# Reordering the sync queue's output stores, x reloads and context loads at the hand-over from batch 0 to batch 1

A Trainium2 kernel in raw Bass, reviewed for correctness before it was run.

## The reference

~~~python
import numpy as np
import jax
import jax.numpy as jnp
def _softmax(x, axis=-1):
    return jax.nn.softmax(x, axis=axis)
def _gelu(x):
    return jax.nn.gelu(x, approximate=True)
def _silu(x):
    return jax.nn.silu(x)
def _sigmoid(x):
    return jax.nn.sigmoid(x)
def _layernorm(x, axis=-1, eps=1e-05):
    m = jnp.mean(x, axis=axis, keepdims=True)
    v = jnp.var(x, axis=axis, keepdims=True)
    return (x - m) / jnp.sqrt(v + eps)
def _scatter_add(tgt, idx, src, axis=0):
    return tgt.at[idx].add(src)
def _segment_sum(src, seg, n):
    return jax.ops.segment_sum(src, seg, n)
kernel_name = 'mk_flamingo_gated_d1_seqx_r2_639a69'
def setup_inputs(seed: int=0):
    np.random.seed(seed)
    _w = jnp.asarray
    def _rec_inputs():
        import jax
        import jax.numpy as jnp
        _rk = jax.random.key(seed)
        x = -0.000125 + 0.9999 * jax.random.normal(jax.random.fold_in(_rk, 1), (2, 1024, 2048), jnp.float32)
        _lenS = 1024 - jax.random.randint(jax.random.fold_in(_rk, 7), (2,), 0, max(1, 1024 // 4) + 1, jnp.int32)
        _lenS2 = 2048 - jax.random.randint(jax.random.fold_in(_rk, 8), (2,), 0, max(1, 2048 // 4) + 1, jnp.int32)
        _ctx_4096P = jax.random.normal(jax.random.fold_in(_rk, 11), (2, 16, 2048), jnp.float32)
        _ctx_4096c = jax.random.dirichlet(jax.random.fold_in(_rk, 511), 0.3 * jnp.ones((16,), jnp.float32), (2, 2048))
        _ctx_4096t = jnp.einsum('bsk,bkd->bsd', _ctx_4096c, _ctx_4096P)
        _ctx_4096t = _ctx_4096t * jax.lax.rsqrt(jnp.mean(jnp.square(_ctx_4096t)) + 1e-12) * 0.953939
        ctx_4096 = -5.72187e-05 + 0.999849 * (_ctx_4096t + 0.3 * jax.random.normal(jax.random.fold_in(_rk, 611), (2, 2048, 2048), jnp.float32))
        _g = jax.random.normal(jax.random.fold_in(_rk, 9001), (2, 1), jnp.float32)
        _g = jnp.sign(_g) * jnp.maximum(jnp.abs(_g), 1.0) + (_g == 0) * 1.0
        g_xattn = _g[0]
        g_ffn = _g[1]
        return (x, ctx_4096, g_xattn, g_ffn)
    x, ctx_4096, g_xattn, g_ffn = _rec_inputs()
    def _L0_xattn_setup():
        import jax, jax.numpy as jnp
        import numpy as np
        QMIN = 0.0
        QMAX = 255.0
        def fake_quant(x, scale, zp):
            s = scale.reshape(())
            z = zp.reshape(())
            q = jnp.clip(jnp.round(x / s + z), QMIN, QMAX)
            return (q - z) * s
        key = jax.random.key(seed)
        k1, k2 = jax.random.split(key)
        B, M, K, N = (4, 1024, 2048, 2048)
        x1 = jax.random.normal(k1, (B, M, K), dtype=jnp.float32)
        x2 = jax.random.normal(k2, (B, K, N), dtype=jnp.float32)
        x1_scale = jnp.full((1,), 8.0 / 255.0, dtype=jnp.float32)
        x1_zp = jnp.full((1,), 128.0, dtype=jnp.float32)
        x2_scale = jnp.full((1,), 8.0 / 255.0, dtype=jnp.float32)
        x2_zp = jnp.full((1,), 128.0, dtype=jnp.float32)
        return {'x1': x1, 'x2': x2, 'x1_scale': x1_scale, 'x1_zp': x1_zp, 'x2_scale': x2_scale, 'x2_zp': x2_zp}
    _L0_xattn_all = _L0_xattn_setup()
    _L0_xattn_in = {k: v for k, v in _L0_xattn_all.items() if k in ('x1_scale', 'x1_zp', 'x2_scale', 'x2_zp')}
    del _L0_xattn_all
    def _L0_ffn_setup():
        import jax, jax.numpy as jnp
        import numpy as np
        EPS = 1e-05
        QN, QP = (-128.0, 127.0)
        key = jax.random.key(seed)
        kx, kw = jax.random.split(key)
        x = jax.random.normal(kx, (4, 1024, 2048), dtype=jnp.float32)
        weight = jax.random.normal(kw, (2048, 2048), dtype=jnp.float32)
        return {'x': x, 'weight': weight}
    _L0_ffn_all = _L0_ffn_setup()
    _L0_ffn_in = {k: v for k, v in _L0_ffn_all.items() if k in ('weight',)}
    del _L0_ffn_all
    return {'x': x, 'ctx_4096': ctx_4096, 'g_xattn': g_xattn, 'g_ffn': g_ffn, 'L0_xattn_x1_scale': _L0_xattn_in['x1_scale'], 'L0_xattn_x1_zp': _L0_xattn_in['x1_zp'], 'L0_xattn_x2_scale': _L0_xattn_in['x2_scale'], 'L0_xattn_x2_zp': _L0_xattn_in['x2_zp'], 'L0_ffn_weight': _L0_ffn_in['weight']}
def reference(x, ctx_4096, g_xattn, g_ffn, L0_xattn_x1_scale, L0_xattn_x1_zp, L0_xattn_x2_scale, L0_xattn_x2_zp, L0_ffn_weight):
    import jax
    import jax.numpy as jnp
    def _L0_xattn_ref(x1, x2, x1_scale, x1_zp, x2_scale, x2_zp):
        import jax, jax.numpy as jnp
        import numpy as np
        QMIN = 0.0
        QMAX = 255.0
        def fake_quant(x, scale, zp):
            s = scale.reshape(())
            z = zp.reshape(())
            q = jnp.clip(jnp.round(x / s + z), QMIN, QMAX)
            return (q - z) * s
        q1 = fake_quant(x1, x1_scale, x1_zp)
        q2 = fake_quant(x2, x2_scale, x2_zp)
        return jnp.matmul(q1, q2)
    def _L0_ffn_ref(x, weight):
        import jax, jax.numpy as jnp
        import numpy as np
        EPS = 1e-05
        QN, QP = (-128.0, 127.0)
        s = QP / jnp.clip(jnp.max(jnp.abs(x), axis=-1, keepdims=True), 1e-05, None)
        q = jnp.clip(jnp.round(x * s), QN, QP)
        xq = q / s
        scale_w = 1.0 / jnp.clip(jnp.mean(jnp.abs(weight)), EPS, None)
        tw = jnp.clip(jnp.round(weight * scale_w), -1.0, 1.0)
        out = jnp.einsum('bsi,oi->bso', xq, tw) / scale_w
        return out
    x = x + jnp.tanh(g_xattn[0]) * _L0_xattn_ref(_layernorm(x, axis=-1), ctx_4096, L0_xattn_x1_scale, L0_xattn_x1_zp, L0_xattn_x2_scale, L0_xattn_x2_zp)
    x = x + jnp.tanh(g_ffn[0]) * _L0_ffn_ref(_layernorm(x, axis=-1), L0_ffn_weight)
    return x
_drawn_inputs = setup_inputs
def setup_inputs(seed=0):
    import zlib
    import numpy as np
    out = dict(_drawn_inputs(seed))
    spreads = {}
    factors = {}
    for name, (base, spread) in spreads.items():
        noise = np.random.default_rng([zlib.crc32(name.encode()), seed]).standard_normal(out[name].shape)
        drawn = base * np.exp(spread * noise) if base else spread * noise
        out[name] = jnp.asarray(drawn.astype(out[name].dtype))
    for name, factor in factors.items():
        out[name] = (out[name] * factor).astype(out[name].dtype)
    return out
~~~

## The kernel before

This version passed the check below.

~~~python
import concourse.bass as bass
from concourse import mybir
from contextlib import ExitStack
def flamingo_gated_block(nc, x, ctx, g_xattn, g_ffn, s1, z1, s2, z2, weight, out):
    f32, bf16 = mybir.dt.float32, mybir.dt.bfloat16
    i8, i16, i32 = mybir.dt.int8, mybir.dt.int16, mybir.dt.int32
    ALU, ACT, AX = mybir.AluOpType, mybir.ActivationFunctionType, mybir.AxisListType
    P = 128
    B, S, D = x.shape
    M = S // P
    K = D // P
    NC = 512
    C = D // NC
    U = C * M
    KP = 2
    PIECES = K // KP
    PW = KP * NC
    NB = 4
    WT = D // P
    TP = 3
    HELD = WT // 2
    TPC = NC // P
    EPS, FLOOR, QP = 1e-5, 1e-5, 127.0
    assert K == WT and M == 2 * NB and K * P == D and ctx.shape == (B, D, D)
    def unit(b, ffn, c, m):
        return (2 * b + ffn) * U + (c // 2) * 2 * M + (m // NB) * 2 * NB + (c % 2) * NB + m % NB
    UPPER = C * PIECES
    AGAIN = UPPER + 2 * HELD
    LATER = AGAIN + 2 * HELD
    def ctx_item(piece):
        return piece if piece < UPPER else LATER + piece - UPPER
    def turn_ln1(b, m):
        return m if b == 0 else 4 * M + m
    def turn_ln2(b, m):
        if b == 1:
            return 5 * M + m
        return M + m if m < 2 else M + TPC + m if m < NB else 2 * M + m
    def turn_w(t):
        return M + 2 + t if t < TPC else M + NB + t if t < HELD else 2 * M + t
    def times(n):
        return sum(1 for i in range(n % TP, n + 1, TP) if not turn_w(HELD) <= i <= turn_w(WT - 1))
    def turned(n):
        return 16 * (n // 2 + 1)
    def again_item(t, half):
        return AGAIN + 2 * (t - HELD) + half
    LN1_OPS, LN2_OPS, PEAK_OPS = 8, 6, 6
    x_t = x.rearrange("b (m p) d -> (b m) p d", p=P)
    out_t = out.rearrange("b (m p) d -> (b m) p d", p=P)
    ctx_t = ctx.rearrange("b (g p i) n -> b g p i n", p=P, i=KP)
    w_t = weight.rearrange("(t p) i -> t p i", p=P)
    es = ExitStack()
    with es:
        def sb(name, shape, dt):
            return es.enter_context(nc.sbuf_tensor(name, shape, dt))
        def sem(name):
            return es.enter_context(nc.semaphore(name))
        h = sb("h", [P, M, D], f32)
        lhs = sb("lhs", [P, M, K, P], bf16)
        q2 = sb("q2", [P, 2, K, NC], bf16)
        tw = sb("tw", [P, C, K, NC], bf16)
        w_held = tw[:, :, :, :].rearrange("p c k n -> p (c k n)").bitcast(f32)
        ring = sb("ring", [P, NB, PW], f32)
        ctx_i8 = sb("ctx_i8", [P, NB, PW], i8)
        tile_i8 = sb("tile_i8", [P, TP, D], i8)
        turned_i8 = sb("turned_i8", [P, 2, D // 2], i16)
        smalls = sb("smalls", [P, 360], f32)
        taken = [0]
        def small(*shape):
            n = shape[0] * (shape[1] if len(shape) > 1 else 1)
            taken[0] += n
            ap = smalls[:, taken[0] - n:taken[0]]
            return ap.rearrange("p (a n) -> p a n", n=shape[1]) if len(shape) > 1 else ap
        raw = small(6)
        th = small(2)
        dz = small(2)
        inv_s = small(2)
        two_inv = small(1)
        gain1 = small(1)
        gate2 = small(1)
        minus_dz = small(2)
        rest = small(2, 2)
        parts = small(3).bitcast(bf16).rearrange("p (i z) -> p i z", z=2)
        odd = small(2)
        odd_sum = small(1)
        odd_zero = small(1).bitcast(i32)
        stats = small(M, 6 * C)
        a1, b1 = small(M), small(M)
        a2, b2 = small(M), small(M)
        half_amax = small(M)
        gain2 = small(M)
        mv, ve, sd, rs, tsd = ([small(2 if i == 0 else 1) for _ in range(2)] for i in range(5))
        hr1 = small(1)
        hr2, nb2 = small(M), small(M)
        amax = small(2)
        inv_amax = small(1)
        w_part = small(2 * HELD + HELD)
        w_sum = small(1)
        w_all = small(1)
        w_mean = small(1)
        w_scale = small(1)
        gate_w = small(1)
        acc = [es.enter_context(nc.psum_tensor(f"acc{i}", [P, NC], f32)) for i in range(NB)]
        spare = es.enter_context(nc.psum_tensor("spare", [P, D], f32))
        gates_in = sem("gates_in")
        quant_in = sem("quant_in")
        x0_in = [sem(f"x0_in{c}") for c in range(C)]
        x_in = [sem(f"x_in{j}") for j in range(NB)]
        ring_in = [sem(f"ring_in{j}") for j in range(NB)]
        held_in = [sem(f"held_in{t}") for t in range(HELD)]
        ring_used = [sem(f"ring_used{j}") for j in range(NB)]
        consts = sem("consts")
        zero_parts = sem("zero_parts")
        tanh_done = sem("tanh_done")
        ctx_ready = sem("ctx_ready")
        ln1 = sem("ln1")
        ln2 = sem("ln2")
        row_done = sem("row_done")
        sqrt1 = sem("sqrt1")
        sqrt2 = sem("sqrt2")
        peak = sem("peak")
        half_ln = sem("half_ln")
        i8_ready = [sem(f"i8_ready{j}") for j in range(TP)]
        turn_done = [sem(f"turn_done{j}") for j in range(2)]
        lhs_x = sem("lhs_x")
        lhs_h = sem("lhs_h")
        tw_ready = sem("tw_ready")
        held_abs = sem("held_abs")
        w_steps = sem("w_steps")
        w_all_done = sem("w_all_done")
        acc_done = sem("acc_done")
        acc_free = sem("acc_free")
        gain2_done = sem("gain2_done")
        stored = [sem(f"stored{j}") for j in range(NB)]
        block = es.enter_context(nc.Block())
        def flat(ap):
            return ap.rearrange("p a n -> p (a n)")
        def converted(n):
            for b in range(B):
                for m in range(M):
                    if n == turn_ln1(b, m):
                        return lhs_x, b * M + m + 1
                    if n == turn_ln2(b, m):
                        return lhs_h, b * M + m + 1
            return tw_ready, next(t for t in range(WT) if n == turn_w(t)) + 1
        def pairs_apart(n):
            return turned_i8[:, n % 2, :].bitcast(i8).rearrange("p (g q i) -> p g i q", q=P, i=2)
        def landed(eng, i):
            eng.wait_ge(ring_in[i % NB], 16 * (i // NB + 1))
        def overwritten(eng, t):
            if t % TPC == 0:
                for n in (turn_w(t // 2), turn_w(t // 2 + 1)):
                    eng.wait_ge(i8_ready[n % TP], times(n))
        def turn(eng, n):
            if n in (turn_ln2(0, 0), turn_ln1(1, 0), turn_ln2(1, 0)):
                eng.wait_ge(turn_done[(n - 1) % 2], turned(n - 1))
            if turn_w(HELD) <= n <= turn_w(WT - 1):
                for half in range(2):
                    i = again_item(HELD + n - turn_w(HELD), half)
                    eng.wait_ge(ring_used[i % NB], i // NB + 1)
            else:
                eng.wait_ge(i8_ready[n % TP], times(n))
            if n >= 2:
                eng.wait_ge(*converted(n - 2))
            eng.dma_start_transpose(turned_i8[:, n % 2, :].rearrange("p (g q) -> p g q", q=P),
                                    tile_i8[:, n % TP, :].bitcast(i16)).then_inc(turn_done[n % 2], 16)
        @block.sync
        def _(sp):
            loads = []
            def pace(landing, value, size):
                behind = 0
                for earlier, reached, its_size in reversed(loads):
                    if behind >= 2:
                        sp.wait_ge(earlier, reached)
                        break
                    behind += its_size
                loads.append((landing, value, size))
            def load_x(b, m):
                pace(x_in[m % NB], 32 * (2 * b + m // NB + (m % NB > 0)), 2)
                if m > NB:
                    sp.wait_ge(x_in[m % NB], 32 * (2 * b + 1))
                for cols in (slice(0, PW), slice(PW, D)):
                    sp.dma_start(h[:, m, cols], x_t[b * M + m][:, cols]).then_inc(x_in[m % NB], 16)
            def load_item(i, src):
                pace(ring_in[i % NB], 16 * (i // NB + 1), 1)
                if i >= NB:
                    sp.wait_ge(ring_used[i % NB], i // NB)
                place = ring[:, i % NB, :]
                sp.dma_start(place if len(src.shape) == 2 else place.rearrange("p (k n) -> p k n", k=KP),
                             src).then_inc(ring_in[i % NB], 16)
            def load_ctx(piece):
                b, c, p = piece // (C * PIECES), piece // PIECES % C, piece % PIECES
                load_item(ctx_item(piece), ctx_t[b, p, :, :, c * NC:(c + 1) * NC])
            def load_upper(first, n):
                load_item(first + n, w_t[HELD + n // 2][:, n % 2 * PW:(n % 2 + 1) * PW])
            def load_held(t):
                pace(held_in[t], 32, 2)
                for s in range(0, D, PW):
                    sp.dma_start(w_held[:, t * D + s:t * D + s + PW], w_t[t][:, s:s + PW]).then_inc(held_in[t], 16)
            def store(b, pair, m):
                cols = slice(pair * 2 * NC, (pair + 1) * 2 * NC)
                sp.wait_ge(acc_free, NB + 1 + unit(b, 1, 2 * pair + 1, m))
                sp.dma_start(out_t[b * M + m][:, cols], h[:, m, cols]).then_inc(stored[m % NB], 16)
            for c in range(C):
                sp.dma_start(h[:, 0, c * NC:(c + 1) * NC], x_t[0][:, c * NC:(c + 1) * NC]).then_inc(x0_in[c], 16)
            for n, v in enumerate((g_xattn, g_ffn)):
                sp.dma_start(raw[:, n:n + 1], v.rearrange("(a n) -> a n", a=1).to_broadcast([P, 1])).then_inc(gates_in, 16)
            def load_pieces(first, end):
                for piece in range(first, end):
                    load_ctx(piece)
            load_pieces(0, 2)
            load_x(0, 1)
            load_pieces(2, 5)
            load_x(0, 2)
            load_pieces(5, 8)
            load_x(0, 3)
            load_pieces(8, 12)
            load_x(0, 4)
            load_pieces(12, 16)
            for m in range(NB + 1, M):
                load_x(0, m)
            load_pieces(16, 20)
            for t in range(HELD):
                load_held(t)
            load_pieces(20, 32)
            for n in range(2 * HELD - 1):
                load_upper(UPPER, n)
            turn(sp, turn_ln2(0, 0))
            load_upper(UPPER, 2 * HELD - 1)
            turn(sp, turn_ln2(0, 1))
            for n in range(NB):
                load_upper(AGAIN, n)
            for t in range(TPC):
                turn(sp, turn_w(t))
            for m in range(2, NB):
                turn(sp, turn_ln2(0, m))
            for t in range(TPC, HELD):
                turn(sp, turn_w(t))
            for m in range(NB, M):
                turn(sp, turn_ln2(0, m))
            for t in range(HELD, WT):
                if t + 2 < WT:
                    for half in range(2):
                        load_upper(AGAIN, 2 * (t + 2 - HELD) + half)
                turn(sp, turn_w(t))
                if t % 2:
                    store(0, 0, t // 2 - NB)
            load_pieces(UPPER, UPPER + PIECES)
            for half in range(2):
                for j in range(NB + 1):
                    m = half * NB + j
                    if j < NB:
                        store(0, 1, m)
                    if j:
                        sp.wait_ge(stored[j - 1], 16 * 2 * (1 + half))
                        load_x(1, m - 1)
                if half == 0:
                    load_pieces(UPPER + PIECES, UPPER + 2 * PIECES)
                    for m in range(NB, M):
                        store(0, 0, m)
            load_pieces(UPPER + 2 * PIECES, UPPER + 4 * PIECES)
            for m in range(M):
                turn(sp, turn_ln2(1, m))
            with sp.Fori(0, 2) as pair:
                with sp.Fori(0, 2) as half:
                    for j in range(NB):
                        sp.wait_ge(acc_free, pair * (2 * M) + half * (2 * NB) + (NB + 1 + unit(1, 1, 1, j)))
                        cols = bass.ds(pair * (2 * NC), 2 * NC)
                        sp.dma_start(out_t[bass.ds(half * NB + (M + j), 1), :, cols].rearrange("o p d -> p (o d)"),
                                     flat(h[:, bass.ds(half * NB + j, 1), cols])).then_inc(stored[j], 16)
            for j in range(NB):
                sp.wait_ge(stored[j], 16 * B * 4)
        @block.gpsimd
        def _(pool):
            def quant(n, tile, scale, offset):
                if n >= TP:
                    pool.wait_ge(turn_done[(n - TP) % 2], turned(n - TP))
                nc.gpsimd.tensor_scalar(tile_i8[:, n % TP, :], tile, scale, offset,
                                        ALU.mult, ALU.add).then_inc(i8_ready[n % TP], 1)
            def quant1(b, m):
                pool.wait_ge(ln1, (b * M + m + 1) * LN1_OPS)
                quant(turn_ln1(b, m), h[:, m, :], a1[:, m:m + 1], b1[:, m:m + 1])
            def quant2(b, m):
                pool.wait_ge(peak, (b * M + m + 1) * PEAK_OPS)
                quant(turn_ln2(b, m), h[:, m, :], a2[:, m:m + 1], b2[:, m:m + 1])
            def ctx_quant(piece):
                i = ctx_item(piece)
                landed(pool, i)
                if piece >= NB:
                    pool.wait_ge(ctx_ready, piece - (NB - 1))
                nc.gpsimd.tensor_scalar(ctx_i8[:, piece % NB, :], ring[:, i % NB, :], inv_s[:, 1:2], dz[:, 1:2],
                                        ALU.mult, ALU.add).then_inc(ring_used[i % NB], 1)
            def held_quant(t):
                quant(turn_w(t), w_held[:, t * D:(t + 1) * D], w_scale[:, 0:1], 0.0)
            def again_quant(t):
                n = turn_w(t)
                pool.wait_ge(turn_done[(n - TP) % 2], turned(n - TP))
                for half in range(2):
                    i = again_item(t, half)
                    landed(pool, i)
                    nc.gpsimd.tensor_scalar(tile_i8[:, n % TP, half * PW:(half + 1) * PW], ring[:, i % NB, :],
                                            w_scale[:, 0:1], 0.0, ALU.mult, ALU.add).then_inc(ring_used[i % NB], 1)
            def step(count, ins):
                count[0] += 1
                ins.then_inc(zero_parts, 1)
                pool.wait_ge(zero_parts, count[0])
            pool.wait_ge(consts, 2)
            G, n = nc.gpsimd, [0]
            step(n, G.tensor_scalar(minus_dz[:, :], dz[:, :], -1.0, 0.0, ALU.mult, ALU.add))
            step(n, G.tensor_copy(parts[:, 0, :], minus_dz[:, :]))
            step(n, G.tensor_tensor(rest[:, 0, :], minus_dz[:, :], parts[:, 0, :], ALU.subtract))
            step(n, G.tensor_copy(parts[:, 1, :], rest[:, 0, :]))
            step(n, G.tensor_tensor(rest[:, 1, :], rest[:, 0, :], parts[:, 1, :], ALU.subtract))
            step(n, G.tensor_copy(parts[:, 2, :], rest[:, 1, :]))
            step(n, G.tensor_tensor(odd[:, :], dz[:, :], dz[:, :], ALU.mult))
            step(n, G.tensor_tensor(odd_sum[:, :], odd[:, 0:1], odd[:, 1:2], ALU.add))
            step(n, G.tensor_scalar(odd_zero[:, :], odd_sum[:, :], 0.0, None, ALU.is_gt))
            for m, pieces in enumerate(((1,), (3,), (5, 7), (8, 9))):
                for piece in pieces:
                    ctx_quant(piece)
                quant1(0, m)
            for piece in range(PIECES + 2, 2 * PIECES):
                ctx_quant(piece)
            for m in range(NB, M):
                quant1(0, m)
            for piece in range(2 * PIECES, 4 * PIECES):
                ctx_quant(piece)
            for m in range(2):
                quant2(0, m)
            pool.wait_ge(w_steps, 1)
            nc.gpsimd.partition_all_reduce(w_all[:, :], w_sum[:, :], P, bass.bass_isa.ReduceOp.add).then_inc(w_all_done, 1)
            pool.wait_ge(w_steps, 3)
            for t in range(1, TPC, 2):
                held_quant(t)
            for m in range(2, NB):
                quant2(0, m)
            for t in range(TPC + 1, HELD, 2):
                held_quant(t)
            for m in range(NB, M):
                quant2(0, m)
            for t in range(HELD + 1, WT, 2):
                again_quant(t)
            for half in range(2):
                for piece in range((4 + half) * PIECES, (5 + half) * PIECES):
                    ctx_quant(piece)
                for m in range(half * NB, (half + 1) * NB):
                    quant1(1, m)
            for piece in range(6 * PIECES, 8 * PIECES):
                ctx_quant(piece)
            for m in range(M):
                quant2(1, m)
        @block.scalar
        def _(act):
            for n, v in enumerate((z1, z2, s1, s2)):
                act.dma_start(raw[:, 2 + n:3 + n], v.rearrange("(a n) -> a n", a=1).to_broadcast([P, 1])).then_inc(quant_in, 16)
            act.wait_ge(gates_in, 2 * 16)
            nc.scalar.activation(th[:, :], raw[:, 0:2], ACT.Tanh).then_inc(tanh_done, 1)
            def ctx_quant(piece):
                i = ctx_item(piece)
                landed(act, i)
                if piece >= NB:
                    act.wait_ge(ctx_ready, piece - (NB - 1))
                nc.scalar.activation(ctx_i8[:, piece % NB, :], ring[:, i % NB, :], ACT.Identity,
                                     bias=dz[:, 1:2], scale=inv_s[:, 1:2]).then_inc(ring_used[i % NB], 1)
            def ctx_bf(piece):
                i, chunk, p = ctx_item(piece), piece // PIECES, piece % PIECES
                act.wait_ge(ring_used[i % NB], i // NB + 1)
                if chunk >= 2:
                    act.wait_ge(acc_done, unit((chunk - 2) // C, 0, (chunk - 2) % C, M - 1) + 1)
                nc.scalar.activation(flat(q2[:, chunk % 2, p * KP:(p + 1) * KP, :]), ctx_i8[:, piece % NB, :],
                                     ACT.Copy).then_inc(ctx_ready, 1)
            def ctx_chunk(chunk):
                for p in range(PIECES):
                    ctx_bf(chunk * PIECES + p)
            def deviation1(b, m):
                act.wait_ge(ln1, (b * M + m) * LN1_OPS + 3)
                nc.scalar.activation(sd[0][:, :], ve[0][:, :], ACT.Sqrt).then_inc(sqrt1, 1)
            def deviation2(b, m):
                act.wait_ge(ln2, (b * M + m) * LN2_OPS + 2)
                nc.scalar.activation(sd[1][:, :], ve[1][:, :], ACT.Sqrt).then_inc(sqrt2, 1)
            def halve(b, m):
                t = b * M + m
                act.wait_ge(ln2, (t + 1) * LN2_OPS)
                if t == 0:
                    act.wait_ge(held_abs, HELD)
                for s in range(2):
                    if t:
                        act.wait_ge(peak, (t - 1) * PEAK_OPS + s + 1)
                    cols = slice(s * PW, (s + 1) * PW)
                    nc.scalar.activation(spare[:, cols], h[:, m, cols], ACT.Identity,
                                         bias=nb2[:, m:m + 1], scale=hr2[:, m:m + 1]).then_inc(half_ln, 1)
            def ln_h_bf(b, m):
                n = turn_ln2(b, m)
                act.wait_ge(turn_done[n % 2], turned(n))
                act.wait_ge(acc_done, unit(b, 0, C - 1, m) + 1)
                nc.scalar.activation(lhs[:, m, :, :].rearrange("p (g i) q -> p g i q", i=2), pairs_apart(n),
                                     ACT.Copy).then_inc(lhs_h, 1)
            def upper_sum(*halves):
                for n in halves:
                    i = UPPER + n
                    landed(act, i)
                    place = ring[:, i % NB, :]
                    nc.scalar.activation(place, place, ACT.Abs, accum_out=w_part[:, n:n + 1]).then_inc(ring_used[i % NB], 1)
            def held_sum(t):
                act.wait_ge(held_in[t], 32)
                if t:
                    act.wait_ge(held_abs, t)
                nc.scalar.activation(spare[:, :], w_held[:, t * D:(t + 1) * D], ACT.Abs,
                                     accum_out=w_part[:, 2 * HELD + t:2 * HELD + t + 1]).then_inc(held_abs, 1)
            def held_quant(t):
                n = turn_w(t)
                act.wait_ge(turn_done[(n - TP) % 2], turned(n - TP))
                act.wait_ge(w_steps, 3)
                nc.scalar.activation(tile_i8[:, n % TP, :], w_held[:, t * D:(t + 1) * D], ACT.Identity,
                                     scale=w_scale[:, 0:1]).then_inc(i8_ready[n % TP], 1)
            def again_quant(t):
                n = turn_w(t)
                act.wait_ge(turn_done[(n - TP) % 2], turned(n - TP))
                for half in range(2):
                    i = again_item(t, half)
                    landed(act, i)
                    nc.scalar.activation(tile_i8[:, n % TP, half * PW:(half + 1) * PW], ring[:, i % NB, :], ACT.Identity,
                                         scale=w_scale[:, 0:1]).then_inc(ring_used[i % NB], 1)
            def weight_bf(t):
                c = t // TPC
                overwritten(act, t)
                n = turn_w(t)
                act.wait_ge(turn_done[n % 2], turned(n))
                nc.scalar.activation(tw[:, c, :, t % TPC * P:(t % TPC + 1) * P].rearrange("p (g i) q -> p g i q", i=2),
                                     pairs_apart(n), ACT.Sign).then_inc(tw_ready, 1)
            act.wait_ge(consts, 2)
            ctx_quant(0)
            deviation1(0, 0)
            ctx_bf(0)
            ctx_bf(1)
            ctx_quant(2)
            turn(act, turn_ln1(0, 0))
            ctx_bf(2)
            deviation1(0, 1)
            ctx_bf(3)
            ctx_quant(4)
            ctx_bf(4)
            turn(act, turn_ln1(0, 1))
            ctx_quant(6)
            deviation1(0, 2)
            ctx_bf(5)
            ctx_bf(6)
            ctx_bf(7)
            turn(act, turn_ln1(0, 2))
            ctx_bf(8)
            deviation1(0, 3)
            ctx_bf(9)
            ctx_bf(10)
            turn(act, turn_ln1(0, 3))
            ctx_bf(11)
            deviation1(0, 4)
            for piece in range(12, 16):
                ctx_bf(piece)
            turn(act, turn_ln1(0, NB))
            deviation1(0, NB + 1)
            for m in range(NB + 2, M):
                deviation1(0, m)
                turn(act, turn_ln1(0, m - 1))
            turn(act, turn_ln1(0, M - 1))
            for t in range(HELD - 2):
                held_sum(t)
            ctx_chunk(2)
            for t in range(HELD - 2, HELD):
                held_sum(t)
            ctx_chunk(3)
            upper_sum(*range(6))
            for m in range(NB):
                deviation2(0, m)
                upper_sum(6 + 3 * m)
                halve(0, m)
                upper_sum(*range(7 + 3 * m, min(9 + 3 * m, 2 * HELD)))
            for m in range(2):
                ln_h_bf(0, m)
                held_quant(2 * m)
            for t in range(TPC):
                weight_bf(t)
            held_quant(TPC)
            ln_h_bf(0, 2)
            for m in range(NB, M):
                deviation2(0, m)
                if m == NB:
                    ln_h_bf(0, 3)
                    held_quant(TPC + 2)
                halve(0, m)
            ln_h_bf(0, NB)
            again_quant(HELD)
            for m in range(NB + 1, M):
                ln_h_bf(0, m)
            for t in range(HELD, WT, 2):
                if t + 2 < WT:
                    again_quant(t + 2)
                weight_bf(t)
                weight_bf(t + 1)
            for half in range(2):
                ctx_chunk(4 + half)
                for j in range(NB):
                    m = half * NB + j
                    deviation1(1, m)
                    turn(act, turn_ln1(1, m))
            ctx_chunk(6)
            ctx_chunk(7)
            for m in range(M):
                deviation2(1, m)
                halve(1, m)
                if m >= 2:
                    ln_h_bf(1, m - 2)
            for m in range(M - 2, M):
                ln_h_bf(1, m)
        @block.tensor
        def _(pe):
            pe.wait_ge(zero_parts, 9)
            other_zero = pe.value_load(odd_zero[0:1, 0:1], min_val=0, max_val=1)
            def zero_point_terms(bank, m, cc):
                with pe.Fori(0, K) as k:
                    mk = lhs[:, bass.ds(m, 1), bass.ds(k, 1), :].rearrange("p a b n -> p (a b n)")
                    ck = q2[:, bass.ds(cc, 1), bass.ds(k, 1), :].rearrange("p a b n -> p (a b n)")
                    ones = [[parts[:, i, z:z + 1] for i in range(3)] for z in range(2)]
                    for i in range(3):
                        nc.tensor.matmul(bank, ones[0][i].to_broadcast([P, P]), ck, start=False, stop=False)
                        nc.tensor.matmul(bank, mk, ones[1][i].to_broadcast([P, NC]), start=False, stop=False)
                        for o in range(3):
                            nc.tensor.matmul(bank, ones[0][i].to_broadcast([P, P]), ones[1][o].to_broadcast([P, NC]),
                                             start=False, stop=False)
            for b in range(B):
                with pe.Fori(0, 2) as pair, pe.Fori(0, 2) as half, pe.Fori(0, 2) as cc:
                    for j in range(NB):
                        m = half * NB + j
                        pe.wait_ge(lhs_x, half * NB + (b * M + j + 1))
                        pe.wait_ge(acc_free, pair * (2 * M) + half * (2 * NB) + cc * NB + (unit(b, 0, 0, j) + 1))
                        for k in range(K):
                            if j == 0 and k % KP == 0:
                                pe.wait_ge(ctx_ready, pair * (2 * PIECES) + cc * PIECES + (b * C * PIECES + k // KP + 1))
                            if k == K - 1:
                                with pe.If(other_zero != 0):
                                    zero_point_terms(acc[j][:, :], m, cc)
                            done = nc.tensor.matmul(acc[j][:, :], flat(lhs[:, bass.ds(m, 1), k, :]), flat(q2[:, bass.ds(cc, 1), k, :]),
                                                    start=(k == 0), stop=(k == K - 1))
                        done.then_inc(acc_done, 1)
                with pe.Fori(0, 2) as pair, pe.Fori(0, 2) as half, pe.Fori(0, 2) as cc:
                    for j in range(NB):
                        m = half * NB + j
                        if b == 0 and j == 0:
                            pe.wait_ge(tw_ready, pair * (2 * TPC) + cc * TPC + TPC)
                        pe.wait_ge(lhs_h, half * NB + (b * M + j + 1))
                        pe.wait_ge(acc_free, pair * (2 * M) + half * (2 * NB) + cc * NB + (unit(b, 1, 0, j) + 1))
                        for k in range(K):
                            done = nc.tensor.matmul(acc[j][:, :], flat(lhs[:, bass.ds(m, 1), k, :]),
                                                    flat(tw[:, bass.ds(pair * 2 + cc, 1), k, :]),
                                                    start=(k == 0), stop=(k == K - 1))
                        done.then_inc(acc_done, 1)
        @block.vector
        def _(dve):
            V = nc.vector
            def step(count, s, ins):
                count[0] += 1
                ins.then_inc(s, 1)
                dve.wait_ge(s, count[0])
            V.memset(gate_w[:, :], 0.0).then_inc(acc_free, NB)
            dve.wait_ge(quant_in, 4 * 16)
            n_const = [0]
            step(n_const, consts, V.tensor_scalar(dz[:, :], raw[:, 2:4], -128.0, None, ALU.add))
            step(n_const, consts, V.reciprocal(inv_s[:, :], raw[:, 4:6]))
            step(n_const, consts, V.tensor_scalar(two_inv[:, :], inv_s[:, 0:1], 2.0, None, ALU.mult))
            def gains():
                dve.wait_ge(tanh_done, 1)
                n = n_const
                step(n, consts, V.tensor_scalar(gain1[:, :], th[:, 0:1], raw[:, 4:5], raw[:, 5:6], ALU.mult, ALU.mult))
                step(n, consts, V.tensor_scalar(gate2[:, :], th[:, 1:2], 2.0 / QP, None, ALU.mult))
            def half_rstd(n, s, i, out, done, count):
                dve.wait_ge(done, count)
                step(n, s, V.reciprocal(rs[i][:, :], sd[i][:, :]))
                step(n, s, V.scalar_tensor_tensor(out=tsd[i][:, :], in0=rs[i][:, :], scalar=ve[i][:, 0:1],
                                                  in1=sd[i][:, :], op0=ALU.mult, op1=ALU.add))
                step(n, s, V.reciprocal(out, tsd[i][:, :]))
            def ln_x_var(b, m):
                if b or m:
                    dve.wait_ge(x_in[m % NB], 32 * (2 * b + m // NB + (1 if m % NB else 0)))
                n = [(b * M + m) * LN1_OPS]
                for c in range(C):
                    if b == m == 0:
                        dve.wait_ge(x0_in[c], 16)
                    last = V.bn_stats(stats[:, m, 6 * c:6 * c + 6], h[:, m, c * NC:(c + 1) * NC])
                step(n, ln1, last)
                step(n, ln1, V.bn_aggr(mv[0][:, :], stats[:, m, :]))
                step(n, ln1, V.tensor_scalar(ve[0][:, :], mv[0][:, 1:2], EPS, None, ALU.add))
            def ln_x_scale(b, m):
                n = [(b * M + m) * LN1_OPS + 3]
                half_rstd(n, ln1, 0, hr1[:, :], sqrt1, b * M + m + 1)
                step(n, ln1, V.tensor_scalar(a1[:, m:m + 1], hr1[:, :], two_inv[:, 0:1], None, ALU.mult))
                step(n, ln1, V.scalar_tensor_tensor(out=b1[:, m:m + 1], in0=mv[0][:, 0:1], scalar=a1[:, m:m + 1], in1=dz[:, 0:1],
                                                    op0=ALU.mult, op1=ALU.subtract, reverse1=True))
            def ln_h_var(b, m):
                n = [(b * M + m) * LN2_OPS]
                dve.wait_ge(row_done, b * M + m + 1)
                step(n, ln2, V.bn_aggr(mv[1][:, :], stats[:, m, :]))
                step(n, ln2, V.tensor_scalar(ve[1][:, :], mv[1][:, 1:2], EPS, None, ALU.add))
            def ln_h_scale(b, m):
                n = [(b * M + m) * LN2_OPS + 2]
                half_rstd(n, ln2, 1, hr2[:, m:m + 1], sqrt2, b * M + m + 1)
                step(n, ln2, V.tensor_scalar(nb2[:, m:m + 1], mv[1][:, 0:1], hr2[:, m:m + 1], -1.0, ALU.mult, ALU.mult))
            def ln_h_max(b, m):
                t = b * M + m
                for s in range(2):
                    dve.wait_ge(half_ln, 2 * t + s + 1)
                    V.tensor_reduce(amax[:, s:s + 1], spare[:, s * PW:(s + 1) * PW], AX.X, ALU.max,
                                    apply_absolute_value=True).then_inc(peak, 1)
            def ln_h_peak(b, m):
                n = [(b * M + m) * PEAK_OPS + 2]
                dve.wait_ge(peak, n[0])
                step(n, peak, V.scalar_tensor_tensor(out=half_amax[:, m:m + 1], in0=amax[:, 0:1], scalar=FLOOR / 2,
                                                     in1=amax[:, 1:2], op0=ALU.max, op1=ALU.max))
                step(n, peak, V.reciprocal(inv_amax[:, :], half_amax[:, m:m + 1]))
                step(n, peak, V.tensor_scalar(a2[:, m:m + 1], hr2[:, m:m + 1], inv_amax[:, 0:1], QP, ALU.mult, ALU.mult))
                step(n, peak, V.tensor_scalar(b2[:, m:m + 1], nb2[:, m:m + 1], inv_amax[:, 0:1], QP, ALU.mult, ALU.mult))
            def ln_x_bf(b, m):
                n = turn_ln1(b, m)
                dve.wait_ge(turn_done[n % 2], turned(n))
                V.tensor_copy(lhs[:, m, :, :].rearrange("p (g i) q -> p g i q", i=2), pairs_apart(n)).then_inc(lhs_x, 1)
            def weight_bf(t):
                c = t // TPC
                overwritten(dve, t)
                n = turn_w(t)
                dve.wait_ge(turn_done[n % 2], turned(n))
                V.tensor_scalar(tw[:, c, :, t % TPC * P:(t % TPC + 1) * P].rearrange("p (g i) q -> p g i q", i=2),
                                pairs_apart(n), 1.0, -1.0, ALU.min, ALU.max).then_inc(tw_ready, 1)
            def add_xattn(b, c, m):
                u = unit(b, 0, c, m)
                hc = h[:, m, c * NC:(c + 1) * NC]
                dve.wait_ge(acc_done, u + 1)
                V.scalar_tensor_tensor(out=hc, in0=acc[m % NB][:, :], scalar=gain1[:, 0:1], in1=hc,
                                       op0=ALU.mult, op1=ALU.add).then_inc(acc_free, 1)
                dve.wait_ge(acc_free, u + NB + 1)
                last = V.bn_stats(stats[:, m, 6 * c:6 * c + 6], hc)
                if c == C - 1:
                    last.then_inc(row_done, 1)
            def add_ffn(b, c, m, u=None):
                if u is None:
                    u, hc, gain = unit(b, 1, c, m), h[:, m, c * NC:(c + 1) * NC], gain2[:, m:m + 1]
                    bank = acc[m % NB]
                    if c == 0:
                        V.tensor_scalar(gain, half_amax[:, m:m + 1], gate_w[:, 0:1], None, ALU.mult).then_inc(gain2_done, 1)
                        dve.wait_ge(gain2_done, b * M + m + 1)
                dve.wait_ge(acc_done, u + 1)
                V.scalar_tensor_tensor(out=hc, in0=bank[:, :], scalar=gain, in1=hc,
                                       op0=ALU.mult, op1=ALU.add).then_inc(acc_free, 1)
            w_n = [0]
            def weight_sum():
                dve.wait_ge(held_abs, HELD)
                for j in range(NB):
                    dve.wait_ge(ring_used[j], AGAIN // NB)
                step(w_n, w_steps, V.tensor_reduce(w_sum[:, :], w_part[:, :], AX.X, ALU.add))
            def weight_scale():
                dve.wait_ge(w_all_done, 1)
                step(w_n, w_steps, V.tensor_scalar(w_mean[:, :], w_all[:, :], 1.0 / (D * D), EPS, ALU.mult, ALU.max))
                step(w_n, w_steps, V.reciprocal(w_scale[:, :], w_mean[:, :]))
                step(w_n, w_steps, V.tensor_scalar(gate_w[:, :], w_mean[:, :], gate2[:, 0:1], None, ALU.mult))
            A, Z = range(NB), range(NB, M)
            def ln_h_step(b, m):
                ln_h_var(b, m)
                if m % NB:
                    ln_h_max(b, m - 1)
                ln_h_scale(b, m)
                if m % NB:
                    ln_h_peak(b, m - 1)
            def ln_h_last(b, m):
                ln_h_max(b, m)
                ln_h_peak(b, m)
            def ln_x(b, m):
                ln_x_var(b, m)
                ln_x_scale(b, m)
            for m in A:
                ln_x(0, m)
                if m == 0:
                    gains()
                else:
                    ln_x_bf(0, m - 1)
            add_xattn(0, 0, 0)
            ln_x(0, 4)
            ln_x_bf(0, NB - 1)
            add_xattn(0, 0, 1)
            add_xattn(0, 0, 2)
            ln_x(0, 5)
            add_xattn(0, 0, 3)
            ln_x(0, 6)
            ln_x_bf(0, 4)
            ln_x_var(0, 7)
            add_xattn(0, 1, 0)
            ln_x_scale(0, 7)
            ln_x_bf(0, 5)
            add_xattn(0, 1, 1)
            ln_x_bf(0, 6)
            add_xattn(0, 1, 2)
            ln_x_bf(0, 7)
            add_xattn(0, 1, 3)
            for c in (0, 1):
                for m in Z:
                    add_xattn(0, c, m)
            for m in A:
                add_xattn(0, 2, m)
            for m in A:
                add_xattn(0, 3, m)
                ln_h_step(0, m)
            weight_sum()
            add_xattn(0, 2, NB)
            weight_scale()
            for m in Z[1:]:
                add_xattn(0, 2, m)
            for m in Z:
                add_xattn(0, 3, m)
                if m == NB:
                    ln_h_last(0, NB - 1)
            ln_h_step(0, NB)
            weight_bf(TPC)
            weight_bf(TPC + 1)
            add_ffn(0, 0, 0)
            ln_h_last(0, NB)
            weight_bf(TPC + 2)
            weight_bf(TPC + 3)
            add_ffn(0, 0, 1)
            ln_h_var(0, NB + 1)
            ln_h_scale(0, NB + 1)
            for m in range(2, NB):
                add_ffn(0, 0, m)
                ln_h_step(0, NB + m)
            add_ffn(0, 1, 0)
            ln_h_last(0, M - 1)
            for m in A[1:]:
                add_ffn(0, 1, m)
            for m in Z:
                add_ffn(0, 0, m)
            for m in Z:
                add_ffn(0, 1, m)
            for c in (2, 3):
                for m in A:
                    add_ffn(0, c, m)
            for m in Z:
                add_ffn(0, 2, m)
                ln_x(1, m - NB)
                if m >= NB + 2:
                    ln_x_bf(1, m - NB - 2)
            for m in Z:
                add_ffn(0, 3, m)
                if m < NB + 2:
                    ln_x_bf(1, m - NB + 2)
            for m in A[:NB - 1]:
                add_xattn(1, 0, m)
            ln_x_var(1, NB)
            add_xattn(1, 0, NB - 1)
            ln_x_scale(1, NB)
            ln_x_var(1, NB + 1)
            add_xattn(1, 1, 0)
            ln_x_scale(1, NB + 1)
            ln_x_var(1, NB + 2)
            add_xattn(1, 1, 1)
            ln_x_scale(1, NB + 2)
            ln_x_bf(1, NB)
            ln_x_var(1, NB + 3)
            add_xattn(1, 1, 2)
            ln_x_scale(1, NB + 3)
            ln_x_bf(1, NB + 1)
            add_xattn(1, 1, 3)
            ln_x_bf(1, NB + 2)
            add_xattn(1, 0, NB)
            ln_x_bf(1, NB + 3)
            for m in Z[1:]:
                add_xattn(1, 0, m)
            for m in Z:
                add_xattn(1, 1, m)
            for m in A:
                add_xattn(1, 2, m)
            for m in A:
                add_xattn(1, 3, m)
                ln_h_step(1, m)
            add_xattn(1, 2, NB)
            ln_h_last(1, NB - 1)
            for m in Z[1:]:
                add_xattn(1, 2, m)
            for m in Z:
                add_xattn(1, 3, m)
                ln_h_step(1, m)
            add_ffn(1, 0, 0)
            ln_h_last(1, M - 1)
            for m in A[1:]:
                add_ffn(1, 0, m)
            for m in A:
                add_ffn(1, 1, m)
            for c in (0, 1):
                for m in Z:
                    add_ffn(1, c, m)
            for half in (A, Z):
                for c in (2, 3):
                    for m in half:
                        add_ffn(1, c, m)
_INS = ["x", "ctx_4096", "g_xattn", "g_ffn", "L0_xattn_x1_scale", "L0_xattn_x1_zp", "L0_xattn_x2_scale",
        "L0_xattn_x2_zp", "L0_ffn_weight"]
def kernel(**inputs):
    import numpy as np
    import concourse.bacc as bacc
    from concourse.bass_utils import run_bass_kernel_spmd
    nc = bacc.Bacc("TRN2", target_bir_lowering=False, num_devices=1, dynamic_dma_scratch_size=64)
    arrays, args = {}, []
    for name in _INS:
        a = np.ascontiguousarray(inputs[name])
        arrays[f"in_{name}"] = a
        args.append(nc.dram_tensor(f"in_{name}", a.shape, mybir.dt.from_np(a.dtype), kind="ExternalInput").ap())
    shape = np.asarray(inputs["x"]).shape
    out = nc.dram_tensor("out", shape, mybir.dt.float32, kind="ExternalOutput").ap()
    flamingo_gated_block(nc, args[0], args[1], args[2], args[3], args[4], args[5], args[6], args[7], args[8], out)
    return run_bass_kernel_spmd(nc, [arrays], core_ids=[0]).results[0]["out"]
~~~

## The change

The sync engine's program between the two batches is rearranged so that output stores and input loads follow the order in which the FFN units finish. The left-half stores of row tiles 4 to 7 now go out before the right-half stores of tiles 0 to 3. A helper `replace` stores a tile's right half, waits until the tile's stores have completed and loads batch 1's x in its place. The second chunk of batch 1's context is split in two, so that x tiles 4 and 5 arrive between its halves and the vector engine gets them earlier.

~~~diff
--- before.py
+++ after.py
@@ -244,20 +244,22 @@
                 turn(sp, turn_w(t))
                 if t % 2:
                     store(0, 0, t // 2 - NB)
             load_pieces(UPPER, UPPER + PIECES)
-            for half in range(2):
-                for j in range(NB + 1):
-                    m = half * NB + j
-                    if j < NB:
+            for m in range(NB, M):
+                store(0, 0, m)
+            def replace(first, end):
+                for m in range(first, end + 1):
+                    if m < end:
                         store(0, 1, m)
-                    if j:
-                        sp.wait_ge(stored[j - 1], 16 * 2 * (1 + half))
+                    if m > first:
+                        sp.wait_ge(stored[(m - 1) % NB], 16 * (3 + (m - 1) // NB))
                         load_x(1, m - 1)
-                if half == 0:
-                    load_pieces(UPPER + PIECES, UPPER + 2 * PIECES)
-                    for m in range(NB, M):
-                        store(0, 0, m)
+            replace(0, NB)
+            load_pieces(UPPER + PIECES, UPPER + PIECES + NB)
+            replace(NB, NB + 2)
+            load_pieces(UPPER + PIECES + NB, UPPER + 2 * PIECES)
+            replace(NB + 2, M)
             load_pieces(UPPER + 2 * PIECES, UPPER + 4 * PIECES)
             for m in range(M):
                 turn(sp, turn_ln2(1, m))
             with sp.Fori(0, 2) as pair:
~~~

## The check

The check is the build for the chip, then a run in the instruction-level simulator with its race detector on. The run must end, and the outputs must be finite and agree with the reference within bounds. The ways it can end:

A. it passes
B. a data race: two accesses to the same memory (SBUF, PSUM or DRAM) that nothing orders, a PSUM bank conflict among them
C. a semaphore race: a wait that different increments can meet, or an increment or clear that is not ordered with a wait and can change what the wait sees
D. deadlock or hang: instructions wait on each other for ever, whether the build finds the cycle, the simulator stops, or the run times out
E. NaN or inf turns up in an output or on the way
F. wrong values: finite, but they differ from the reference by more than the check allows
G. a read of memory that was never written or still holds another tile's data, or an access out of bounds
H. the build refuses the kernel: no space, an operand or instruction that the hardware rules do not allow, or a check of the builder such as low-precision accumulation
I. the chip stops the program with an error

## The review, before the run

Constants: M=8, NB=4, PIECES=8, UPPER=32, TP=3. Only the sync queue's order and its `stored` thresholds change.

**`stored` counts (highest risk).** The weight loop issues `store(0, 0, 0..3)`, which brings each `stored[j]` to 16. The moved `store(0, 0, m)` for m=4..7 brings it to 32, and `store(0, 1, j)` to 48. `replace(0, NB)` waits for `16 * (3 + (m - 1) // NB)`, which is 48 for tiles 0..3. Exactly three stores on that semaphore have been issued by then, so only full completion of all three meets the wait. For tiles 4..7 the wait is 64 with exactly four issued. The next user of `stored[0]`, `store(0, 1, 4)`, comes after the wait for 48. The `Fori` stores add 64, and the last wait of `16 * B * 4` = 128 matches. No partial mixture can satisfy a wait.

**`h` overwritten by `load_x(1, m)`.** Both halves of tile m must have left SBUF first. The 48 covers `store(0,0,m)` and `store(0,1,m)` for m<4, and the 64 covers them for m≥4. `store` also waits for `acc_free`, so the vector writes are ordered. Pool's earlier reads of `h` precede sync's own `turn` waits on `i8_ready`.

**Loop edges of `replace`.** `replace(4, 6)` stores 4 and 5, then loads 4 (`stored[0]`≥64) and 5 (`stored[1]`≥64). `replace(6, 8)` does 6 and 7. Each tile is stored and loaded once. Pieces 40..43, 44..47 and 48..63 are loaded once, in ring order.

**`acc_free` waits.** Vector frees units in number order. `store(0,0,4+j)` waits for 49+j, `store(0,1,j)` for 57+j and `store(0,1,4+j)` for 65+j. The new order is monotone; the old one went from 57..60 back to 49..52.

**`x_in` sharing.** `load_x` guards only `if m > NB`, so tile 4 has no explicit guard. `load_x(1,2)` finds `load_x(1,1)` two units behind and waits for `load_x(1,0)`, `x_in[0]`≥64, before `load_x(1,4)` raises it to 96. Tiles 5..7 wait explicitly for 96 and end at 128. Vector's thresholds agree.

**`pace` and ring.** Piece 44 waits for `x_in[0]`≥96 and piece 46 for `x_in[1]`≥128. Both loads are already issued and neither semaphore has a later load outstanding. Items 72..75 need `ring_used`≥18, which comes from pieces 36..39. Items 76..79 need 19, from pieces 40..43.

**Deadlock (the place that deserves the least trust).** Pieces 44..47 now stand behind `store(0,1,4)` and `store(0,1,5)`.
- Those need `add_ffn(0,3,4)` and `add_ffn(0,3,5)`. In vector's program they follow `ln_x(1,3)` and `ln_x_bf(1,2)`.
- `ln_x(1,3)` and `ln_x_bf(1,2)` need x tiles 0..3, ACT's `deviation1` and `turn`, and Pool's `quant1(1,0..2)`. Pool and ACT reach these after pieces 32..39 only, and all of those inputs are issued earlier on sync.
- Pool's `ctx_quant(40)` follows `quant1(1,3)`, whose x tile is loaded before piece 40.
- `replace(6, 8)` needs `add_ffn(0,3,6)` and `add_ffn(0,3,7)`, behind `ln_x_bf(1,3)`. Again nothing past piece 39 is needed.
- ACT's `deviation1(1,4)` follows `ctx_chunk(5)`. All of pieces 40..47 are issued without needing it.
- Chunk 6 needs `acc_done` of xattn column chunk 0, tile 7, hence `load_x(1,7)`, which still precedes piece 48.

No cycle closes.

**Orders that the old sequence gave implicitly.** `load_x(1,4)` and `load_x(1,5)` no longer follow pieces 44..47. What vector then writes (`stats`, `ve`, `a1`, `b1`) is protected by its own `sqrt1` waits and the older turn chain, not by those loads.

**Unchanged.** PSUM use, transposes and their stream waits, arithmetic, shapes and dtypes are as before. Stores go to distinct parts of `out`.

Chances: A 93%, B 1.5%, C 1.5%, D 2.5%, E 0.2%, F 0.6%, G 0.3%, H 0.3%, I 0.1%.

Forecast: A

## The result

The version passed the check.

## An earlier try

An earlier version of this change failed with a semaphore race:

~~~text
SemaphoreRace: SP (I-417) waits for semaphore $151 stored0 >= 32, which can be met by SP (I-405) (incremented it to 32) and also by SP (I-413) (incremented it to 48): on hardware the wait may pass after either.
~~~

From that version to this one:

~~~diff
--- before.py
+++ after.py
@@ -252,7 +252,7 @@
                     if m < end:
                         store(0, 1, m)
                     if m > first:
-                        sp.wait_ge(stored[(m - 1) % NB], 16 * 2 * (1 + (m - 1) // NB))
+                        sp.wait_ge(stored[(m - 1) % NB], 16 * (3 + (m - 1) // NB))
                         load_x(1, m - 1)
             replace(0, NB)
             load_pieces(UPPER + PIECES, UPPER + PIECES + NB)
~~~

## Why

**Completion counts on `stored`.** This is the riskiest place, and the earlier try decides it. Four semaphores carry all output stores, and row tile m uses `stored[m % NB]`. In the version before the change, `stored[0]` saw `store(0, 0, 0)` and `store(0, 1, 0)`, bringing it to 32. The wait for 32 came next, and only then did `store(0, 0, 4)` go out.

The change moves `store(0, 0, m)` for m = 4..7 ahead of the right-half stores of tiles 0..3. On `stored[0]` the totals become 16 for `store(0, 0, 0)`, 32 for `store(0, 0, 4)` and 48 for `store(0, 1, 0)`. The other three semaphores follow the same pattern.

The earlier try kept a threshold of `16 * 2 * (1 + (m - 1) // NB)`, which is 32 for tiles 0..3. The tool reported that `stored0 >= 32` could be met by an increment to 32 and also by one to 48. By the count above, these belong to `store(0, 0, 4)` and `store(0, 1, 0)`. The wait therefore no longer proved that `store(0, 1, 0)` had finished reading `h`, yet `load_x(1, 0)` writes that tile next. Whether the overwrite would have spoiled the output was not run.

The passing version waits for `16 * (3 + (m - 1) // NB)`.
- For tiles 0..3 this is 48, with exactly three stores issued on the semaphore.
- For tiles 4..7 it is 64, with exactly four. Both formulas give 64 here, so only the lower four thresholds needed correcting.

Each threshold equals the whole total issued so far, so no subset of stores can meet it. The Trainium skill's page on DMA bandwidth and descriptors supports this: a DMA's increments arrive piecemeal from several engines, and transfers sharing a semaphore can fill each other's counts. The wait for 48 also covers `store(0, 0, 4)`, which the reload of tile 0 does not need. This cannot add a deadlock, because that store has already been issued.

**Later users of the same semaphores.** `store(0, 1, 4)` would raise `stored[0]` to 64. It sits in `replace(NB, NB + 2)`, and `replace(0, NB)` has already waited for 48 on all four semaphores. Batch 1 adds four stores per semaphore, so the last wait, `16 * B * 4` = 128, remains correct.

**Stores against vector writes.** `store` waits on `acc_free`. The thresholds are now 49..52, then 57..60, then 65..68, in the order in which vector frees those units.

**Shared `x_in` counts.** `load_x(1, 4)` has no explicit guard, since the test is `if m > NB`. The `pace` call of `load_x(1, 2)` waits for `x_in[0]` at 64, before `load_x(1, 4)` raises it to 96. Tiles 5..7 wait for 96 themselves.

**Deadlock.** In sync's code, pieces 44..47 now stand after `store(0, 1, 4)` and `store(0, 1, 5)`, which wait for `add_ffn(0, 3, 4)` and `add_ffn(0, 3, 5)`. In vector's code, `ln_x(1, 3)` and, for the second, `ln_x_bf(1, 2)` stand before these. They need x tiles 0..3 and the Pool and ACT work that follows pieces 32..39. Sync issues all those inputs before the two stores. The run ended, which agrees.

**Not settled.** Nothing shown measures whether the new order is faster. The earlier try's diff shows only the threshold line, and the passing run shows the whole schedule to be accepted without testing each guard alone.

## On a chip

The pass leaves open how the DMAs' completions interleave in time on a chip, and whether the new order gains anything there; no chip run is shown. The skill page on DMA says that completion is not FIFO per issuing engine, and by the code the changed `stored` waits do not rely on such an order, since each asks for the full total issued.

## The review in hindsight

The forecast was right. The deciding step was the count under `stored`: "Exactly three stores on that semaphore have been issued by then, so only full completion of all three meets the wait." The earlier try failed at precisely this count, with 32 in place of 48. The review also checked the wait for 64 and the final 128, and it closed the less visible `x_in` case, where tile 4 has no explicit guard.

One detail of the deadlock trace is loose. It says `add_ffn(0,3,4)` and `add_ffn(0,3,5)` both follow `ln_x(1,3)` and `ln_x_bf(1,2)`. In vector's last loop over `Z` for that batch, `add_ffn(0, 3, m)` comes first and `ln_x_bf(1, m - NB + 2)` after it. Thus `add_ffn(0,3,4)` precedes `ln_x_bf(1,2)`, and of the two only `add_ffn(0,3,5)` follows it. The argument assumed a stricter order than the code has, so its conclusion stands.

## What to carry to other kernels

When DMAs that share a completion semaphore are reordered, recount every wait on it: a threshold that was the full total in the old order can become a partial total in the new one. For each such semaphore and each threshold waited for, write down the DMAs issued on it up to the last one that the wait must cover, and require the threshold to equal the sum of their increments. Check too that the next DMA on that semaphore is issued only after a wait has shown that this total was reached. Then place each moved wait in its engine's code and confirm that nothing it depends on stands behind that wait, in its own engine's code or through another engine.
